# A change to a kernel

A Trainium2 kernel in Tile for eight cores. Each change is traced through the code before it is run; then its result is given, and at the end why.

## The inputs

From the reference program:

~~~python
kernel_name = 'mk_vit_tower_cls_d1_tok_img512_r4_51b2c3'
~~~

The reference program's inputs, by name, type and shape, before any split over the cores:

~~~text
x: bfloat16 [64, 3, 96, 96]
cls_tok: bfloat16 [1, 1, 128]
L0_tok_w: bfloat16 [128, 768]
L0_tok_b: bfloat16 [128]
L0_attn_Wq: bfloat16 [128, 128]
L0_attn_Wk: bfloat16 [128, 128]
L0_attn_Wv: bfloat16 [128, 128]
L0_attn_Wb: bfloat16 [8, 128]
L0_attn_mixing: bfloat16 [8, 128]
L0_attn_Wd: bfloat16 [128, 128]
L0_attn_bd: bfloat16 [128]
L0_ffn_g1: bfloat16 [128, 8]
L0_ffn_g2: bfloat16 [8, 128, 8]
L0_ffn_W1: bfloat16 [8, 8, 128, 256]
L0_ffn_b1: bfloat16 [8, 8, 256]
L0_ffn_W2: bfloat16 [8, 8, 256, 128]
L0_ffn_b2: bfloat16 [8, 8, 128]
~~~

## The kernel

This version passes the check below.

~~~python
import numpy as np
import concourse.bass as bass
import concourse.tile as tile
import ml_dtypes
from concourse import mybir
from concourse.kernels.custom_comms.mesh import tile_mesh_allgather_device
BF = mybir.dt.bfloat16
F32 = mybir.dt.float32
ALU = mybir.AluOpType
ACTF = mybir.ActivationFunctionType
X = mybir.AxisListType.X
L = 37
NB = 8
T = NB * L
TP = 100
NT = 3
NTOK = TP * NT
LAG = 12
NPRE = 5
def input_shard_spec():
    return {"x": (("core_a", "core_b", "hbm"), None, None, None)}
def kernel(tc: tile.TileContext, ins: dict, outs: list) -> None:
    nc = tc.nc
    out = outs[0]
    x = ins["x"]
    consts = np.zeros((128, 128), np.float32)
    consts[:, :128] = np.eye(128)
    ind = np.zeros((2, NTOK), np.float32)
    for t in range(T):
        ind[1 if t % L == 0 else 0, t] = 1.0
    consts_d = nc.inline_tensor(consts.astype(ml_dtypes.bfloat16), name="consts_tab")
    ind_d = nc.inline_tensor(ind.astype(ml_dtypes.bfloat16), name="ind_tab")
    from contextlib import ExitStack
    with ExitStack() as es:
        wp = es.enter_context(tc.sbuf_pool(name="wp", bufs=1))
        sp = es.enter_context(tc.sbuf_pool(name="sp", bufs=1))
        hp = es.enter_context(tc.sbuf_pool(name="hp", bufs=1))
        dp = es.enter_context(tc.tile_pool(name="dp", bufs=1, space=bass.MemoryType.DRAM))
        pp = es.enter_context(tc.psum_pool(name="pp", bufs=1))
        def bank(shape, dtype, name):
            return pp.tile(shape, dtype, name=name, tag="w", bufs=6)
        xs = sp.tile([96, 3, 768], BF, name="xs")
        xv = x.rearrange("b c (k r) w -> c b k (r w)", r=8)
        tokw = sp.tile([128, 768], BF, name="tokw")
        wqk = sp.tile([128, 2, 128], BF, name="wqk")
        wvd_in = sp.tile([128, 2, 128], BF, name="wvd_in")
        nc.scalar.dma_start(out=tokw[:], in_=ins["L0_tok_w"][:, :])
        for c in range(3):
            eng = (nc.sync, nc.scalar, nc.sync)[c]
            for b0 in range(0, 8, 8):
                eng.dma_start(out=xs[:, c, :], in_=xv[c])
        idb = sp.tile([128, 128], BF, name="idb")
        nc.gpsimd.dma_start(out=idb[:], in_=consts_d[:, :])
        mw = sp.tile([16, 128], BF, name="mw")
        nc.gpsimd.dma_start(out=mw[0:8], in_=ins["L0_attn_mixing"][:, :])
        nc.gpsimd.dma_start(out=mw[8:16], in_=ins["L0_attn_Wb"][:, :])
        indt = sp.tile([2, NTOK], BF, name="indt")
        nc.gpsimd.dma_start(out=indt[:], in_=ind_d[:, :])
        bc2 = sp.tile([2, 128], BF, name="bc2")
        nc.gpsimd.dma_start(out=bc2[0:1], in_=ins["L0_tok_b"][None, :])
        nc.gpsimd.dma_start(out=bc2[1:2], in_=ins["cls_tok"][0])
        nc.sync.dma_start(out=wqk[:, 0, :], in_=ins["L0_attn_Wq"][:, :])
        nc.sync.dma_start(out=wqk[:, 1, :], in_=ins["L0_attn_Wk"][:, :])
        nc.scalar.dma_start(out=wvd_in[:, 0, :], in_=ins["L0_attn_Wv"][:, :])
        nc.scalar.dma_start(out=wvd_in[:, 1, :], in_=ins["L0_attn_Wd"][:, :])
        bd = sp.tile([1, 128], BF, name="bd")
        nc.gpsimd.dma_start(out=bd[:], in_=ins["L0_attn_bd"][None, :])
        gtb = sp.tile([128, 72], BF, name="gtb")
        nc.gpsimd.dma_start(out=gtb[:, 0:8], in_=ins["L0_ffn_g1"][:, :])
        nc.gpsimd.dma_start(out=gtb[:, 8:72].rearrange("d (g e) -> d g e", g=8), in_=ins["L0_ffn_g2"].rearrange("g d e -> d g e"))
        b1n = sp.tile([64, 256], BF, name="b1n")
        nc.gpsimd.dma_start(out=b1n[:], in_=ins["L0_ffn_b1"].rearrange("g e h -> (g e) h"))
        b2n = sp.tile([64, 128], BF, name="b2n")
        nc.gpsimd.dma_start(out=b2n[:], in_=ins["L0_ffn_b2"].rearrange("g e h -> (g e) h"))
        w1s, w2s = [], []
        for g in range(8):
            w1s.append(wp.tile([128, 8, 256], BF, name=f"w1_{g}"))
            w2s.append(wp.tile([128, 8, 2, 128], BF, name=f"w2_{g}"))
        nc.scalar.preload_act_table_set("natural_log_exp_and_others")
        ones = sp.tile([1, 128], BF, name="ones")
        nc.vector.memset(ones[:], 1.0)
        epst = sp.tile([128, 1], F32, name="epst")
        nc.vector.memset(epst[:], 1e-5)
        pT = sp.tile([128, 6, NTOK], BF, name="pT")
        nc.vector.memset(pT[:, :, 0:T].rearrange("p k (b l) -> p k b l", l=L)[:, :, :, 0], 0.0)
        nc.vector.memset(pT[:, :, T:], 0.0)
        onesE = sp.tile([128, 2, 2, 16], BF, name="onesE")
        nc.vector.memset(onesE[:], 0.0)
        nc.vector.memset(onesE[:, 0, 0, :], 1.0)
        nc.vector.memset(onesE[:, 1, 1, :], 1.0)
        xnT = sp.tile([128, 7 * L + 64 + 1], BF, name="xnT")
        nc.vector.memset(xnT[:, NTOK:], 0.0)
        AT = sp.tile([128, NB * 8 * L + 4], BF, name="AT")
        nc.vector.memset(AT[:, NB * 8 * L:], 0.0)
        ctxT = sp.tile([128, NTOK], BF, name="ctxT")
        nc.vector.memset(ctxT[:, T:], 0.0)
        vm = sp.tile([128, 2, 4, 4, 2, 16], BF, name="vm")
        nc.vector.memset(vm[:], 0.0)
        yT = sp.tile([128, NTOK], BF, name="yT")
        nc.vector.memset(yT[:, T:], 0.0)
        mine = sp.tile([128, NT, 128], BF, name="mine")
        nc.vector.memset(mine[:], 0.0)
        nc.gpsimd.memset(w1s[0][:, 0, 0:1], 0.0)
        for g in range(8):
            nc.sync.dma_start(out=w1s[g][:], in_=ins["L0_ffn_W1"][g].rearrange("e d h -> d e h"))
            nc.sync.dma_start(out=w2s[g][:], in_=ins["L0_ffn_W2"][g].rearrange("e (p j) d -> p e j d", j=2))
        idf = sp.tile([128, 128], F32, name="idf")
        nid = sp.tile([100, 100], BF, name="nid")
        nc.vector.tensor_copy(idf[:], idb[:])
        nc.vector.tensor_scalar(nid[:], idb[0:100, 0:100], -1.0, None, op0=ALU.mult)
        pw = bank([128, 6, 128], BF, "pw")
        for k in range(6):
            nc.tensor.transpose(pw[:, k, :], tokw[:, k * 128:(k + 1) * 128], idb[:])
        wT = sp.tile([128, 6, 128], BF, name="wT")
        nc.scalar.copy(wT[:], pw[:])
        xr = sp.tile([96, 3, 6, 8, 16], BF, name="xr")
        for c in range(3):
            nc.vector.tensor_copy(xr[:, c], xs[:, c].rearrange("p (i w j) -> p w i j", i=8, w=6))
            pt = bank([128, 6, 96], BF, f"pt{c}")
            for w in range(6):
                nc.tensor.transpose(pt[:, w, :], xr[:, c, w].rearrange("p i j -> p (i j)"), idb[0:96, 0:96])
            ptv = pt.rearrange("p w (b k s) -> p s b k w", b=8, s=2)
            for s in range(2):
                for bh in range(2):
                    bs = slice(bh * 4, bh * 4 + 4)
                    dst = pT[:, c * 2 + s, bh * 4 * L:(bh * 4 + 4) * L].rearrange("p (b l) -> p b l", l=L)[:, :, 1:37].rearrange("p b (k w) -> p b k w", w=6)
                    if s == 0:
                        nc.vector.tensor_copy(dst, ptv[:, s, bs])
                    else:
                        nc.scalar.copy(dst, ptv[:, s, bs])
        h_ps = pp.tile([TP, NT, 128], F32, name="h_ps", tag="h", bufs=1)
        first = True
        for k in range(6):
            for j in range(NT):
                nc.tensor.matmul(h_ps[:, j, :], lhsT=pT[:, k, j::NT], rhs=wT[:, k, :], start=first, stop=False, skip_group_check=True)
                first = False
        for j in range(NT):
            nc.tensor.matmul(h_ps[:, j, :], lhsT=indt[:, j::NT], rhs=bc2[:], start=False, stop=True, skip_group_check=True)
        pm = bank([128, 16], BF, "pm")
        nc.tensor.transpose(pm[:], mw[:], idb[0:16, 0:16])
        mwT = sp.tile([128, 16], F32, name="mwT")
        nc.vector.tensor_scalar(mwT[:], pm[:], 0.25, None, op0=ALU.mult)
        wkm = sp.tile([128, 8, 128], BF, name="wkm")
        for h in range(8):
            nc.vector.tensor_scalar(wkm[:, h, :], wqk[:, 1, :], mwT[:, h:h + 1], None, op0=ALU.mult)
        M = sp.tile([128, 8, 128], BF, name="M")
        for i in range(2):
            pM = bank([128, 4, 128], F32, f"pM{i}")
            nc.tensor.matmul(pM[:], lhsT=wqk[:, 0, :], rhs=wkm[:, i * 4:(i + 1) * 4, :], start=True, stop=True)
            nc.scalar.copy(M[:, i * 4:(i + 1) * 4, :], pM[:])
        wvd = sp.tile([128, 2, 128], BF, name="wvd")
        pv = bank([128, 2, 128], BF, "pv")
        nc.tensor.transpose(pv[:, 0, :], wvd_in[:, 0, :], idb[:])
        nc.tensor.transpose(pv[:, 1, :], wvd_in[:, 1, :], idb[:])
        nc.scalar.copy(wvd[:], pv[:])
        def layernorm(outs_, name, mid=None):
            st = sp.tile([TP, NT, 6], F32, name=name + "st")
            mv = sp.tile([TP, NT, 2], F32, name=name + "mv")
            lv = sp.tile([TP, NT], F32, name=name + "lv")
            rs = sp.tile([TP, NT], F32, name=name + "rs")
            for j in range(NT):
                nc.vector.bn_stats(st[:, j, :], h_ps[:, j, :])
                nc.vector.bn_aggr(mv[:, j, :], st[:, j, :])
            nc.scalar.activation(lv[:], mv[:, :, 1], ACTF.Ln, bias=epst[0:TP, :])
            nc.scalar.activation(rs[:], lv[:], ACTF.Exp, scale=-0.5)
            if mid is not None:
                mid()
            for j in range(NT):
                nc.vector.tensor_scalar(outs_[:, j, :], h_ps[:, j, :], mv[:, j, 0:1], rs[:, j:j + 1], op0=ALU.subtract, op1=ALU.mult)
        xn = sp.tile([TP, NT, 128], BF, name="xn")
        layernorm(xn, "l1")
        pxt = bank([128, NT, TP], BF, "pxt")
        for j in range(NT):
            nc.tensor.transpose(pxt[:, j, :], xn[:, j, :], idb[0:TP, 0:TP])
        nc.vector.tensor_copy(xnT[:, 0:NTOK].rearrange("p (t j) -> p j t", j=NT), pxt[:])
        ATv = AT[:, 0:NB * 8 * L].rearrange("p (b h l) -> p b h l", b=NB, h=8)
        for h in range(8):
            pA = bank([128, T], F32, f"pA{h}")
            nc.tensor.matmul(pA[:], lhsT=M[:, h, :], rhs=xnT[:, 0:T], start=True, stop=True)
            pAv = pA.rearrange("p (b l) -> p b l", b=NB)
            if h % 2 == 0:
                nc.vector.tensor_scalar(ATv[:, :, h, :], pAv, mwT[:, 8 + h:9 + h], None, op0=ALU.add)
            else:
                nc.scalar.activation(ATv[:, :, h, :], pAv, ACTF.Identity, bias=mwT[:, 8 + h:9 + h])
        gt = sp.tile([128, 72], F32, name="gt")
        nc.gpsimd.tensor_copy(gt[:], gtb[:])
        pb = bank([128, 2, 64], BF, "pb")
        b1v = b1n.rearrange("e (p j) -> e j p", j=2)
        for j in range(2):
            nc.tensor.transpose(pb[:, j, :], b1v[:, j, :], idb[0:64, 0:64])
        b1T = sp.tile([128, 2, 64], F32, name="b1T")
        nc.scalar.copy(b1T[:], pb[:])
        for j in range(NT):
            nc.tensor.matmul(h_ps[:, j, :], lhsT=ones[:, 0:TP], rhs=bd[:], start=False, stop=False, skip_group_check=True)
        pvv = bank([128, 4, 128], F32, "pvv")
        for b in range(8):
            o = 64 * (b % 2)
            nc.tensor.matmul(pvv[o:o + 64, b // 2, :], lhsT=xnT[:, b * L:b * L + 64], rhs=wvd[:, 0, :], start=True, stop=True, tile_position=(0, o))
        mxs, PTs = [], []
        pSs, pSTs = [], []
        for i in range(4):
            pS = bank([100, 6, L], F32, f"pS{i}")
            for q in range(6):
                b, ch = 2 * i + q // 3, q % 3
                o = b * 8 * L + ch * 100
                nc.tensor.matmul(pS[:, q, :], lhsT=AT[:, o:o + 100], rhs=xnT[:, b * L:(b + 1) * L], start=True, stop=True)
            mx = sp.tile([100, 6], BF, name=f"mx{i}")
            nc.vector.tensor_reduce(mx[:], pS[:], axis=X, op=ALU.max)
            mxs.append(mx)
        pvw = pvv.rearrange("p i (h two c) -> p i h two c", two=2, c=16)
        nc.scalar.copy(vm[:, 0, :, :, 0, :], pvw[:, :, :, 0, :])
        nc.scalar.copy(vm[:, 1, :, :, 1, :], pvw[:, :, :, 1, :])
        pCD = [pp.tile([128, 2, 4, L], F32, name="pCD0", tag="y", bufs=1), bank([128, 2, 4, L], F32, "pCD1")]
        for i in range(4):
            pST = bank([128, 8 * L], F32, f"pST{i}")
            for u in range(2):
                b, o = 2 * i + u, 64 * u
                nc.tensor.matmul(pST[o:o + 64, :], lhsT=xnT[:, b * L:b * L + 64], rhs=AT[:, b * 8 * L:(b + 1) * 8 * L], start=True, stop=False, tile_position=(0, o), skip_group_check=True)
            for u in range(2):
                o = 64 * u
                for ch in range(3):
                    n = 100 if ch < 2 else 96
                    nc.tensor.matmul(pST[o:o + 64, ch * 100:ch * 100 + n], lhsT=mxs[i][:, u * 3 + ch:u * 3 + ch + 1].to_broadcast([100, 64]), rhs=nid[:, 0:n], start=False, stop=ch == 2, tile_position=(0, o), skip_group_check=True)
            PT = sp.tile([128, 8, L], BF, name=f"PT{i}")
            nc.scalar.activation(PT[:], pST.rearrange("p (h l) -> p h l", h=8), ACTF.Exp)
            PTs.append(PT)
        for i in range(4):
            for which in (1, 0):
                for hq in range(4):
                    for par in range(2):
                        for u in range(2):
                            o = 64 * u
                            lt = (vm[o:o + L, par, i, hq] if which == 0 else onesE[o:o + L, par]).rearrange("p a c -> p (a c)")
                            nc.tensor.matmul(pCD[u][32 * hq:32 * hq + 32, which, i, :], lhsT=lt, rhs=PTs[i][o:o + L, 2 * hq + par, :],
                                             start=par == 0, stop=par == 1, tile_position=(o, 32 * hq), skip_group_check=True)
        ctv = ctxT[:, 0:T].rearrange("p (i u l) -> p u i l", u=2, l=L)
        for u in range(2):
            rD = sp.tile([128, 4, L], F32, name=f"rD{u}")
            lD = sp.tile([128, 4, L], F32, name=f"lD{u}")
            nc.scalar.activation(lD[:], pCD[u][:, 1], ACTF.Ln)
            nc.scalar.activation(rD[:], lD[:], ACTF.Exp, scale=-1.0)
            nc.vector.tensor_tensor(ctv[:, u], pCD[u][:, 0], rD[:], op=ALU.mult)
        for j in range(NT):
            nc.tensor.matmul(h_ps[:, j, :], lhsT=ctxT[:, j:NTOK:NT], rhs=wvd[:, 1, :], start=False, stop=True, skip_group_check=True)
        xf = sp.tile([TP, NT, 128], F32, name="xf")
        layernorm(xf, "l2")
        pxf = bank([128, NT, TP], F32, "pxf")
        for j in range(NT):
            nc.tensor.transpose(pxf[:, j, :], xf[:, j, :], idf[0:TP, 0:TP])
        xfT = sp.tile([128, NTOK], F32, name="xfT")
        xtT = sp.tile([128, NTOK], BF, name="xtT")
        nc.vector.tensor_copy(xfT[:], pxf.rearrange("p j t -> p (j t)"))
        nc.scalar.copy(xtT.rearrange("p (t j) -> p j t", j=NT), pxf[:])
        pl = bank([TP, NT, 72], F32, "pl")
        for j in range(NT):
            nc.tensor.matmul(pl[:, j, :], lhsT=xfT[:, j * TP:(j + 1) * TP], rhs=gt[:], start=True, stop=True)
        R = NT * 9
        def rt(name, shape=(TP, R, 8)):
            return sp.tile(list(shape), F32, name=name)
        def bc8(ap):
            return ap.unsqueeze(2).to_broadcast([TP, R, 8])
        order = [(g, e) for g in range(8) for e in range(8)]
        hbs = {}
        def layer1(k, dve=True):
            g, e = order[k]
            hb = hp.tile([128, 2, T], BF, name="hb", tag="hb", bufs=LAG + 4)
            hbs[k] = hb
            w1v = w1s[g].rearrange("d e (p j) -> d e j p", j=2)
            for j in range(2):
                z = bank([128, T], F32, "z")
                nc.tensor.matmul(z[:], lhsT=w1v[:, e, j, :], rhs=xtT[:, 0:T], start=True, stop=True)
                bias = b1T[:, j, g * 8 + e:g * 8 + e + 1]
                if dve and j == 1 and e % 2 == 1:
                    nc.vector.tensor_scalar(hb[:, j, :], z[:], bias, 0.0, op0=ALU.add, op1=ALU.max)
                else:
                    nc.scalar.activation(hb[:, j, :], z[:], ACTF.Relu, bias=bias)
        plv = pl.rearrange("p j (r e) -> p (j r) e", e=8)
        m1, lz, ez, u2, m2, sel, cu, den, rden = rt("m1", (TP, R)), rt("lz"), rt("ez"), rt("u2"), rt("m2", (TP, R)), rt("sel"), rt("cu"), rt("den", (TP, R)), rt("rden", (TP, R))
        nc.vector.tensor_reduce(m1[:], plv, axis=X, op=ALU.max)
        nc.vector.tensor_tensor(lz[:], plv, bc8(m1[:]), op=ALU.subtract)
        nc.scalar.activation(ez[:], lz[:], ACTF.Exp)
        nc.vector.tensor_scalar(u2[:], lz[:], 0.0, -1e30, op0=ALU.is_ge, op1=ALU.mult)
        nc.vector.tensor_tensor(u2[:], u2[:], lz[:], op=ALU.add)
        nc.vector.tensor_reduce(m2[:], u2[:], axis=X, op=ALU.max)
        nc.vector.tensor_tensor(sel[:], lz[:], bc8(m2[:]), op=ALU.is_ge)
        nc.vector.tensor_tensor(cu[:], sel[:], ez[:], op=ALU.mult)
        nc.vector.tensor_reduce(den[:], cu[:], axis=X, op=ALU.add)
        nc.vector.reciprocal(rden[:], den[:])
        c1 = rt("c1", (TP, NT, 8))
        cv = cu.rearrange("p (j r) e -> p j r e", j=NT)
        rv = rden.rearrange("p (j r) -> p j r", j=NT)
        nc.vector.tensor_tensor(c1[:], cv[:, :, 0, :], rv[:, :, 0:1].to_broadcast([TP, NT, 8]), op=ALU.mult)
        nc.vector.tensor_tensor(c1[:], c1[:], rv[:, :, 1:9], op=ALU.mult)
        cg = sp.tile([TP, NT, 8, 8], BF, name="cg")
        for j in range(NT):
            nc.vector.tensor_tensor(cg[:, j], cv[:, j, 1:9, :], c1[:, j].unsqueeze(2).to_broadcast([TP, 8, 8]), op=ALU.mult)
        for k in range(NPRE):
            layer1(k, dve=False)
        pcT = bank([64, NT, TP], BF, "pcT")
        for j in range(NT):
            nc.tensor.transpose(pcT[:, j, :], cg[:, j].rearrange("p g e -> p (g e)"), idb[0:TP, 0:TP])
        cT = sp.tile([64, NTOK], BF, name="cT")
        nc.vector.tensor_copy(cT.rearrange("p (t j) -> p j t", j=NT), pcT[:])
        cd = dp.tile([64, T], BF, name="cd")
        nc.sync.dma_start(out=cd[:], in_=cT[:, 0:T])
        cbc = []
        for g in range(8):
            cb = wp.tile([128, 8, T], BF, name=f"cb{g}")
            nc.sync.dma_start(out=cb[:], in_=cd[g * 8:(g + 1) * 8, :].partition_broadcast(128))
            cbc.append(cb)
        y_ps = pp.tile([128, T], F32, name="y_ps", tag="y", bufs=1)
        nc.tensor.matmul(y_ps[:], lhsT=b2n[:], rhs=cT[:, 0:T], start=True, stop=False, skip_group_check=True)
        def layer2(k):
            g, e = order[k]
            hb = hbs.pop(k)
            hg = hp.tile([128, 2, T], BF, name="hg", tag="hg", bufs=4)
            cb = cbc[g][:, e, :]
            if e % 2 == 0:
                nc.vector.tensor_tensor(hg[:], hb[:], cb.unsqueeze(1).to_broadcast([128, 2, T]), op=ALU.mult)
            else:
                nc.gpsimd.tensor_tensor(hg[:, 0, :], hb[:, 0, :], cb, op=ALU.mult)
                nc.vector.tensor_tensor(hg[:, 1, :], hb[:, 1, :], cb, op=ALU.mult)
            for j in (1, 0):
                nc.tensor.matmul(y_ps[:], lhsT=w2s[g][:, e, j, :], rhs=hg[:, j, :], start=False, stop=k == 63 and j == 0, skip_group_check=True)
        for k in range(NPRE, 64 + LAG):
            if k < 64:
                layer1(k)
            if k >= LAG:
                layer2(k - LAG)
        nc.vector.tensor_copy(yT[:, 0:T], y_ps[:])
        for j in range(NT):
            nc.tensor.matmul(h_ps[:, j, :], lhsT=yT[:, j:NTOK:NT], rhs=idb[:], start=False, stop=True, skip_group_check=True)
        nc.vector.tensor_copy(mine[0:TP], h_ps[:])
        every = wp.tile([128, 8, NT * 128], BF, name="every")
        tile_mesh_allgather_device(tc, every[:], mine.rearrange("p j d -> p (j d)"), "R p f -> S p R f", replica_groups=[list(range(8))])
        ov = out.rearrange("(r b) l d -> r (b l) d", r=8)
        n = T // NT
        nc.sync.dma_start(out=ov[:, 0:n * NT, :].rearrange("r (p j) d -> p r (j d)", j=NT), in_=every[0:n])
        nc.scalar.dma_start(out=ov[:, n * NT:T, :].rearrange("r (p j) d -> p r (j d)", p=1), in_=every[n:n + 1, :, 0:(T - n * NT) * 128])
~~~

## The check

Each version is built for the chip and then run in the instruction-level simulator with its race detector on. The run must end, and the outputs must be finite and agree with the reference within bounds. A version can fail by a data race, a semaphore race, a deadlock, NaN or inf, wrong values, a read of memory that it has not written, or a refusal by the build. The simulator fills memory that was never written with NaN and refuses most reads of bytes that still belong to an earlier tile. Tile gives a tile its slot at its first write; tiles of one tag take their slots in the order in which the code first writes them, while other ready work may be reordered; a deadlock over slots is found when the kernel is built. The race detector takes semaphore waits and drains, with what follows from them, as order. Queue order serves between TensorE's matmuls and transposes, except in the row-tile case below; on another engine it does not order a compute instruction's write after an earlier compute instruction's read, whatever the distance. It also counts as data races, when nothing orders them, two engines on one PSUM bank and 32-partition quadrant, reads included; two matmuls from different row tiles of one tiling mode into one bank and quadrant; and two Pool instructions in which different Q7 cores both read or both write the same 16 partitions, the cores being counted from each operand's start partition. A wait on an engine's compute instruction covers its earlier compute instructions. Most reads of SBUF or PSUM bytes last written under another tensor's name are refused, padding included.

## Change 1, to the kernel above

~~~diff
--- before.py
+++ after.py
@@ -6,6 +6,9 @@
 from concourse.kernels.custom_comms.mesh import tile_mesh_allgather_device
 BF = mybir.dt.bfloat16
 F32 = mybir.dt.float32
+F16 = mybir.dt.float16
+I32 = mybir.dt.int32
+ENG = mybir.EngineType
 ALU = mybir.AluOpType
 ACTF = mybir.ActivationFunctionType
 X = mybir.AxisListType.X
@@ -15,8 +18,8 @@
 TP = 100
 NT = 3
 NTOK = TP * NT
-LAG = 12
-NPRE = 5
+PEG = 2
+LAG = 2
 def input_shard_spec():
     return {"x": (("core_a", "core_b", "hbm"), None, None, None)}
 def kernel(tc: tile.TileContext, ins: dict, outs: list) -> None:
@@ -29,14 +32,23 @@
     for t in range(T):
         ind[1 if t % L == 0 else 0, t] = 1.0
     consts_d = nc.inline_tensor(consts.astype(ml_dtypes.bfloat16), name="consts_tab")
+    uc = np.ones((128, 3 * TP), np.float32)
+    uc[:TP, :TP] = np.triu(np.ones((TP, TP)), 1) - 1000.0 * np.eye(TP)
+    io = np.zeros((128, 304), np.float32)
+    io[:, 0:300] = np.arange(300)[None, :] - 1000.0
+    for t in range(NT):
+        io[:, 300 + t] = np.arange(128) + 100 * t - 1000.0
+    uc_d = nc.inline_tensor(uc.astype(ml_dtypes.bfloat16), name="uc_tab")
+    io_d = nc.inline_tensor(io.astype(np.float16), name="io_tab")
     ind_d = nc.inline_tensor(ind.astype(ml_dtypes.bfloat16), name="ind_tab")
     from contextlib import ExitStack
     with ExitStack() as es:
         wp = es.enter_context(tc.sbuf_pool(name="wp", bufs=1))
-        sp = es.enter_context(tc.sbuf_pool(name="sp", bufs=1))
-        hp = es.enter_context(tc.sbuf_pool(name="hp", bufs=1))
+        front = ExitStack()
         dp = es.enter_context(tc.tile_pool(name="dp", bufs=1, space=bass.MemoryType.DRAM))
-        pp = es.enter_context(tc.psum_pool(name="pp", bufs=1))
+        ph = es.enter_context(tc.psum_pool(name="ph", bufs=1))
+        sp = front.enter_context(tc.sbuf_pool(name="sp", bufs=1))
+        pp = front.enter_context(tc.psum_pool(name="pp", bufs=1))
         def bank(shape, dtype, name):
             return pp.tile(shape, dtype, name=name, tag="w", bufs=6)
         xs = sp.tile([96, 3, 768], BF, name="xs")
@@ -49,7 +61,7 @@
             eng = (nc.sync, nc.scalar, nc.sync)[c]
             for b0 in range(0, 8, 8):
                 eng.dma_start(out=xs[:, c, :], in_=xv[c])
-        idb = sp.tile([128, 128], BF, name="idb")
+        idb = wp.tile([128, 128], BF, name="idb")
         nc.gpsimd.dma_start(out=idb[:], in_=consts_d[:, :])
         mw = sp.tile([16, 128], BF, name="mw")
         nc.gpsimd.dma_start(out=mw[0:8], in_=ins["L0_attn_mixing"][:, :])
@@ -65,13 +77,15 @@
         nc.scalar.dma_start(out=wvd_in[:, 1, :], in_=ins["L0_attn_Wd"][:, :])
         bd = sp.tile([1, 128], BF, name="bd")
         nc.gpsimd.dma_start(out=bd[:], in_=ins["L0_attn_bd"][None, :])
-        gtb = sp.tile([128, 72], BF, name="gtb")
+        gtb = wp.tile([128, 72], BF, name="gtb")
         nc.gpsimd.dma_start(out=gtb[:, 0:8], in_=ins["L0_ffn_g1"][:, :])
         nc.gpsimd.dma_start(out=gtb[:, 8:72].rearrange("d (g e) -> d g e", g=8), in_=ins["L0_ffn_g2"].rearrange("g d e -> d g e"))
-        b1n = sp.tile([64, 256], BF, name="b1n")
-        nc.gpsimd.dma_start(out=b1n[:], in_=ins["L0_ffn_b1"].rearrange("g e h -> (g e) h"))
-        b2n = sp.tile([64, 128], BF, name="b2n")
+        b2n = wp.tile([64, 128], BF, name="b2n")
         nc.gpsimd.dma_start(out=b2n[:], in_=ins["L0_ffn_b2"].rearrange("g e h -> (g e) h"))
+        uct = wp.tile([128, 3 * TP], BF, name="uct")
+        nc.gpsimd.dma_start(out=uct[:], in_=uc_d[:, :])
+        iot = wp.tile([128, 304], F16, name="iot")
+        nc.gpsimd.dma_start(out=iot[:], in_=io_d[:, :])
         w1s, w2s = [], []
         for g in range(8):
             w1s.append(wp.tile([128, 8, 256], BF, name=f"w1_{g}"))
@@ -96,11 +110,22 @@
         nc.vector.memset(ctxT[:, T:], 0.0)
         vm = sp.tile([128, 2, 4, 4, 2, 16], BF, name="vm")
         nc.vector.memset(vm[:], 0.0)
-        yT = sp.tile([128, NTOK], BF, name="yT")
-        nc.vector.memset(yT[:, T:], 0.0)
-        mine = sp.tile([128, NT, 128], BF, name="mine")
+        mine = wp.tile([128, NT, 128], BF, name="mine")
         nc.vector.memset(mine[:], 0.0)
         nc.gpsimd.memset(w1s[0][:, 0, 0:1], 0.0)
+        cg = wp.tile([TP, NT, 128], BF, name="cg")
+        nc.gpsimd.memset(cg[:], 0.0)
+        cTs = wp.tile([8, 8, NTOK], BF, name="cTs")
+        nc.gpsimd.memset(cTs[:], 0.0)
+        b1z = wp.tile([128, 64 * 256], BF, name="b1z")
+        nc.gpsimd.memset(b1z[:], 0.0)
+        nc.gpsimd.dma_start(out=b1z[0:1, :], in_=ins["L0_ffn_b1"].rearrange("g e h -> (g e h)").unsqueeze(0))
+        XgT = wp.tile([128, 8, NTOK], BF, name="XgT")
+        nc.gpsimd.memset(XgT[:], 0.0)
+        Ysb = wp.tile([128, 8, NTOK], BF, name="Ysb")
+        nc.gpsimd.memset(Ysb[:], 0.0)
+        cbp = wp.tile([128, PEG, 8, NTOK], BF, name="cbp")
+        nc.gpsimd.memset(cbp[:], 0.0)
         for g in range(8):
             nc.sync.dma_start(out=w1s[g][:], in_=ins["L0_ffn_W1"][g].rearrange("e d h -> d e h"))
             nc.sync.dma_start(out=w2s[g][:], in_=ins["L0_ffn_W2"][g].rearrange("e (p j) d -> p e j d", j=2))
@@ -128,7 +153,7 @@
                         nc.vector.tensor_copy(dst, ptv[:, s, bs])
                     else:
                         nc.scalar.copy(dst, ptv[:, s, bs])
-        h_ps = pp.tile([TP, NT, 128], F32, name="h_ps", tag="h", bufs=1)
+        h_ps = ph.tile([TP, NT, 128], F32, name="h_ps", tag="h", bufs=1)
         first = True
         for k in range(6):
             for j in range(NT):
@@ -184,12 +209,6 @@
                 nc.scalar.activation(ATv[:, :, h, :], pAv, ACTF.Identity, bias=mwT[:, 8 + h:9 + h])
         gt = sp.tile([128, 72], F32, name="gt")
         nc.gpsimd.tensor_copy(gt[:], gtb[:])
-        pb = bank([128, 2, 64], BF, "pb")
-        b1v = b1n.rearrange("e (p j) -> e j p", j=2)
-        for j in range(2):
-            nc.tensor.transpose(pb[:, j, :], b1v[:, j, :], idb[0:64, 0:64])
-        b1T = sp.tile([128, 2, 64], F32, name="b1T")
-        nc.scalar.copy(b1T[:], pb[:])
         for j in range(NT):
             nc.tensor.matmul(h_ps[:, j, :], lhsT=ones[:, 0:TP], rhs=bd[:], start=False, stop=False, skip_group_check=True)
         pvv = bank([128, 4, 128], F32, "pvv")
@@ -248,41 +267,45 @@
         for j in range(NT):
             nc.tensor.transpose(pxf[:, j, :], xf[:, j, :], idf[0:TP, 0:TP])
         xfT = sp.tile([128, NTOK], F32, name="xfT")
-        xtT = sp.tile([128, NTOK], BF, name="xtT")
         nc.vector.tensor_copy(xfT[:], pxf.rearrange("p j t -> p (j t)"))
-        nc.scalar.copy(xtT.rearrange("p (t j) -> p j t", j=NT), pxf[:])
+        xb = wp.tile([TP, NT, 128], BF, name="xb")
+        nc.gpsimd.tensor_copy(xb[:], xf[:])
         pl = bank([TP, NT, 72], F32, "pl")
         for j in range(NT):
             nc.tensor.matmul(pl[:, j, :], lhsT=xfT[:, j * TP:(j + 1) * TP], rhs=gt[:], start=True, stop=True)
         R = NT * 9
-        def rt(name, shape=(TP, R, 8)):
-            return sp.tile(list(shape), F32, name=name)
-        def bc8(ap):
-            return ap.unsqueeze(2).to_broadcast([TP, R, 8])
-        order = [(g, e) for g in range(8) for e in range(8)]
-        hbs = {}
-        def layer1(k, dve=True):
-            g, e = order[k]
-            hb = hp.tile([128, 2, T], BF, name="hb", tag="hb", bufs=LAG + 4)
-            hbs[k] = hb
-            w1v = w1s[g].rearrange("d e (p j) -> d e j p", j=2)
-            for j in range(2):
-                z = bank([128, T], F32, "z")
-                nc.tensor.matmul(z[:], lhsT=w1v[:, e, j, :], rhs=xtT[:, 0:T], start=True, stop=True)
-                bias = b1T[:, j, g * 8 + e:g * 8 + e + 1]
-                if dve and j == 1 and e % 2 == 1:
-                    nc.vector.tensor_scalar(hb[:, j, :], z[:], bias, 0.0, op0=ALU.add, op1=ALU.max)
-                else:
-                    nc.scalar.activation(hb[:, j, :], z[:], ACTF.Relu, bias=bias)
+        def rt(name, shape=(TP, R, 8), dt=F32):
+            return sp.tile(list(shape), dt, name=name)
+        def bcl(ap, n):
+            return ap.unsqueeze(2).to_broadcast([TP, n, 8])
+        plg = pl[:, :, 0:8]
+        g1m, glz, gu, g2m = rt("g1m", (TP, NT)), rt("glz", (TP, NT, 8)), rt("gu", (TP, NT, 8)), rt("g2m", (TP, NT))
+        selg = wp.tile([TP, NT, 8], BF, name="selg")
+        nc.vector.tensor_reduce(g1m[:], plg, axis=X, op=ALU.max)
+        nc.vector.tensor_tensor(glz[:], plg, bcl(g1m[:], NT), op=ALU.subtract)
+        nc.vector.tensor_scalar(gu[:], glz[:], 0.0, -1e30, op0=ALU.is_ge, op1=ALU.mult)
+        nc.vector.tensor_tensor(gu[:], gu[:], glz[:], op=ALU.add)
+        nc.vector.tensor_reduce(g2m[:], gu[:], axis=X, op=ALU.max)
+        nc.vector.tensor_tensor(selg[:], glz[:], bcl(g2m[:], NT), op=ALU.is_ge)
+        ppos = bank([TP, 4, 8], F32, "ppos")
+        for j in range(NT):
+            for i in range(j + 1):
+                nc.tensor.matmul(ppos[:, j, :], lhsT=uct[0:TP, 0:TP] if i == j else uct[0:TP, TP:2 * TP], rhs=selg[:, i, :], start=i == 0, stop=i == j, skip_group_check=True)
+        for i in range(NT):
+            nc.tensor.matmul(ppos[:, 3, :], lhsT=uct[0:TP, TP:2 * TP], rhs=selg[:, i, :], start=i == 0, stop=i == NT - 1, skip_group_check=True)
+        posP = wp.tile([TP, NT, 8], F32, name="posP")
+        cntI = wp.tile([1, 8], I32, name="cntI")
+        nc.vector.tensor_scalar(cntI[:], ppos[0:1, 3, :], 4.0, None, op0=ALU.max)
+        nc.vector.tensor_copy(posP[:], ppos[:, 0:3, :])
         plv = pl.rearrange("p j (r e) -> p (j r) e", e=8)
         m1, lz, ez, u2, m2, sel, cu, den, rden = rt("m1", (TP, R)), rt("lz"), rt("ez"), rt("u2"), rt("m2", (TP, R)), rt("sel"), rt("cu"), rt("den", (TP, R)), rt("rden", (TP, R))
         nc.vector.tensor_reduce(m1[:], plv, axis=X, op=ALU.max)
-        nc.vector.tensor_tensor(lz[:], plv, bc8(m1[:]), op=ALU.subtract)
+        nc.vector.tensor_tensor(lz[:], plv, bcl(m1[:], R), op=ALU.subtract)
         nc.scalar.activation(ez[:], lz[:], ACTF.Exp)
         nc.vector.tensor_scalar(u2[:], lz[:], 0.0, -1e30, op0=ALU.is_ge, op1=ALU.mult)
         nc.vector.tensor_tensor(u2[:], u2[:], lz[:], op=ALU.add)
         nc.vector.tensor_reduce(m2[:], u2[:], axis=X, op=ALU.max)
-        nc.vector.tensor_tensor(sel[:], lz[:], bc8(m2[:]), op=ALU.is_ge)
+        nc.vector.tensor_tensor(sel[:], lz[:], bcl(m2[:], R), op=ALU.is_ge)
         nc.vector.tensor_tensor(cu[:], sel[:], ez[:], op=ALU.mult)
         nc.vector.tensor_reduce(den[:], cu[:], axis=X, op=ALU.add)
         nc.vector.reciprocal(rden[:], den[:])
@@ -291,47 +314,131 @@
         rv = rden.rearrange("p (j r) -> p j r", j=NT)
         nc.vector.tensor_tensor(c1[:], cv[:, :, 0, :], rv[:, :, 0:1].to_broadcast([TP, NT, 8]), op=ALU.mult)
         nc.vector.tensor_tensor(c1[:], c1[:], rv[:, :, 1:9], op=ALU.mult)
-        cg = sp.tile([TP, NT, 8, 8], BF, name="cg")
-        for j in range(NT):
-            nc.vector.tensor_tensor(cg[:, j], cv[:, j, 1:9, :], c1[:, j].unsqueeze(2).to_broadcast([TP, 8, 8]), op=ALU.mult)
-        for k in range(NPRE):
-            layer1(k, dve=False)
-        pcT = bank([64, NT, TP], BF, "pcT")
-        for j in range(NT):
-            nc.tensor.transpose(pcT[:, j, :], cg[:, j].rearrange("p g e -> p (g e)"), idb[0:TP, 0:TP])
-        cT = sp.tile([64, NTOK], BF, name="cT")
-        nc.vector.tensor_copy(cT.rearrange("p (t j) -> p j t", j=NT), pcT[:])
-        cd = dp.tile([64, T], BF, name="cd")
-        nc.sync.dma_start(out=cd[:], in_=cT[:, 0:T])
-        cbc = []
+        for j in range(NT):
+            nc.vector.tensor_tensor(cg[:, j, 0:64].rearrange("p (g e) -> p g e", g=8), cv[:, j, 1:9, :], c1[:, j].unsqueeze(2).to_broadcast([TP, 8, 8]), op=ALU.mult)
+        front.close()
+        hp = es.enter_context(tc.sbuf_pool(name="hp", bufs=1))
+        pz = es.enter_context(tc.psum_pool(name="pz", bufs=1))
+        def misc(shape, dtype, name):
+            return pz.tile(shape, dtype, name=name, tag="m", bufs=2)
+        regs = {}
+        for eng, e in ((ENG.PE, nc.tensor), (ENG.Activation, nc.scalar), (ENG.DVE, nc.vector)):
+            _, vals = nc.values_load_multi_w_load_instructions(cntI[0:1, 0:8], engines=[eng], min_val=4, max_val=NTOK,
+                                                               skip_runtime_bounds_check_because="counts of at most 300 tokens, at least 4 by the max")
+            for q in range(2):
+                rs = [e.shape_register(q * 4 + i) for i in range(4)]
+                e.move_shape(rs, [[(1, vals[q * 4 + i])] for i in range(4)])
+                for i in range(4):
+                    regs[eng, "n", q * 4 + i] = rs[i]
+                if eng == ENG.Activation:
+                    for base, step, key in ((8, 512, "z"), (16, NTOK, "h")):
+                        rs = [e.shape_register(base + q * 4 + i) for i in range(4)]
+                        e.move_shape(rs, [[(1, vals[q * 4 + i]), (step, 2)] for i in range(4)])
+                        for i in range(4):
+                            regs[eng, key, q * 4 + i] = rs[i]
+        def rP(ap, g):
+            return ap.shape_from_register(regs[ENG.PE, "n", g])
+        def rA(ap, g, key="n"):
+            return ap.shape_from_register(regs[ENG.Activation, key, g])
+        def rV(ap, g):
+            return ap.shape_from_register(regs[ENG.DVE, "n", g])
+        pb = hp.tile([TP, 8, NTOK], F16, name="pb")
+        D = hp.tile([TP, 8, NT, NTOK], BF, name="D")
+        cd = dp.tile([8, 8, NTOK], BF, name="cd")
         for g in range(8):
-            cb = wp.tile([128, 8, T], BF, name=f"cb{g}")
-            nc.sync.dma_start(out=cb[:], in_=cd[g * 8:(g + 1) * 8, :].partition_broadcast(128))
-            cbc.append(cb)
-        y_ps = pp.tile([128, T], F32, name="y_ps", tag="y", bufs=1)
-        nc.tensor.matmul(y_ps[:], lhsT=b2n[:], rhs=cT[:, 0:T], start=True, stop=False, skip_group_check=True)
+            for j in range(NT):
+                nc.vector.tensor_scalar(rV(D[:, g, j, :], g), rV(iot[0:TP, 0:NTOK], g), posP[:, j, g:g + 1], None, op0=ALU.is_equal)
+            px = misc([128, NTOK], F32, "px")
+            for j in range(NT):
+                nc.tensor.matmul(rP(px[:], g), lhsT=xb[:, j, :], rhs=rP(D[:, g, j, :], g), start=j == 0, stop=j == NT - 1)
+            nc.scalar.activation(rA(XgT[:, g, :], g), rA(px[:], g), ACTF.Copy)
+            if g < PEG:
+                for e2 in range(4):
+                    pc = pz.tile([128, 2, 512], F32, name="pc", tag="z", bufs=2)
+                    for i in range(2):
+                        c = 8 * g + e2 * 2 + i
+                        for j in range(NT):
+                            nc.tensor.matmul(rP(pc[:, i, 0:NTOK], g), lhsT=cg[:, j, c:c + 1].to_broadcast([TP, 128]), rhs=rP(D[:, g, j, :], g), start=j == 0, stop=j == NT - 1)
+                    nc.scalar.activation(rA(cbp[:, g, e2 * 2:e2 * 2 + 2, :], g, "h"), rA(pc[:, :, 0:NTOK], g, "z"), ACTF.Copy)
+            else:
+                pg = misc([72, NTOK], F32, "pg")
+                for j in range(NT):
+                    nc.tensor.matmul(rP(pg[:], g), lhsT=cg[:, j, 8 * g:8 * g + 72], rhs=rP(D[:, g, j, :], g), start=j == 0, stop=j == NT - 1)
+                nc.scalar.activation(rA(cTs[:, g, :], g), rA(pg[0:8, :], g), ACTF.Copy)
+        nc.sync.dma_start(out=cd[:, PEG:8, :], in_=cTs[:, PEG:8, :])
+        cbs = [cbp[:, g] for g in range(PEG)]
+        for g in range(PEG, 8):
+            cb = hp.tile([128, 8, NTOK], BF, name="cb", tag="cb", bufs=4)
+            nc.sync.dma_start(out=cb[:], in_=cd[:, g, :].partition_broadcast(128))
+            cbs.append(cb)
+        for g in range(8):
+            pq = misc([TP, NTOK], F32, "pq")
+            for j in range(NT):
+                nc.tensor.matmul(pq[:, j * TP:NTOK], lhsT=selg[:, j, g:g + 1].to_broadcast([TP, TP]), rhs=uct[0:TP, 0:NTOK - j * TP], start=j == 0, stop=j == NT - 1, skip_group_check=True)
+            nc.scalar.copy(pb[:, g, :], pq[:])
+        iof = wp.tile([128, NT], F32, name="iof")
+        nc.vector.tensor_copy(iof[:], iot[:, 300:303])
+        pcT = misc([64, NT, TP], BF, "pcT")
+        for j in range(NT):
+            nc.tensor.transpose(pcT[:, j, :], cg[:, j, 0:64], idb[0:TP, 0:TP])
+        cT = hp.tile([64, NT, TP], BF, name="cT")
+        nc.vector.tensor_copy(cT[:], pcT[:])
+        for j in range(NT):
+            nc.tensor.matmul(h_ps[:, j, :], lhsT=cT[:, j, :], rhs=b2n[:], start=False, stop=True, skip_group_check=True)
+        Xes, hs, ys = {}, {}, {}
+        def gate(g):
+            Xe = hp.tile([128, 8, NTOK], BF, name="Xe", tag="Xe", bufs=2)
+            Xes[g] = Xe
+            def part(eng, a, b):
+                eng.tensor_tensor(Xe[:, a:b, :], XgT[:, g, :].unsqueeze(1).to_broadcast([128, b - a, NTOK]), cbs[g][:, a:b, :], op=ALU.mult)
+            part(nc.gpsimd, 6, 7)
+            part(nc.vector, 0, 3)
+            part(nc.gpsimd, 7, 8)
+            part(nc.vector, 3, 6)
+        def layer1(k):
+            g, e = k // 8, k % 8
+            z = pz.tile([128, 2, 512], F32, name="z", tag="z", bufs=2)
+            w1v = w1s[g].rearrange("d e (p j) -> d e j p", j=2)
+            bv = b1z[:, (g * 8 + e) * 256:(g * 8 + e + 1) * 256].rearrange("k (p j) -> k j p", j=2)
+            for j in range(2):
+                nc.tensor.matmul(rP(z[:, j, 0:NTOK], g), lhsT=bv[:, j, :], rhs=rP(cbs[g][:, e, :], g), start=True, stop=False, skip_group_check=True)
+                nc.tensor.matmul(rP(z[:, j, 0:NTOK], g), lhsT=w1v[:, e, j, :], rhs=rP(Xes[g][:, e, :], g), start=False, stop=True, skip_group_check=True)
+            h = hp.tile([128, 2, NTOK], BF, name="h", tag="h", bufs=6)
+            hs[k] = h
+            nc.scalar.activation(rA(h[:], g, "h"), rA(z[:, :, 0:NTOK], g, "z"), ACTF.Relu)
         def layer2(k):
-            g, e = order[k]
-            hb = hbs.pop(k)
-            hg = hp.tile([128, 2, T], BF, name="hg", tag="hg", bufs=4)
-            cb = cbc[g][:, e, :]
-            if e % 2 == 0:
-                nc.vector.tensor_tensor(hg[:], hb[:], cb.unsqueeze(1).to_broadcast([128, 2, T]), op=ALU.mult)
-            else:
-                nc.gpsimd.tensor_tensor(hg[:, 0, :], hb[:, 0, :], cb, op=ALU.mult)
-                nc.vector.tensor_tensor(hg[:, 1, :], hb[:, 1, :], cb, op=ALU.mult)
-            for j in (1, 0):
-                nc.tensor.matmul(y_ps[:], lhsT=w2s[g][:, e, j, :], rhs=hg[:, j, :], start=False, stop=k == 63 and j == 0, skip_group_check=True)
-        for k in range(NPRE, 64 + LAG):
+            g, e = k // 8, k % 8
+            if e == 0:
+                ys[g] = pz.tile([128, NTOK], F32, name="yg", tag="y", bufs=1)
+            h = hs.pop(k)
+            for j in range(2):
+                nc.tensor.matmul(rP(ys[g][:], g), lhsT=w2s[g][:, e, j, :], rhs=rP(h[:, j, :], g), start=e == 0 and j == 0, stop=e == 7 and j == 1, skip_group_check=True)
+            if e == 7:
+                nc.scalar.activation(rA(Ysb[:, g, :], g), rA(ys[g][:], g), ACTF.Copy)
+        def combine(g):
+            pY = misc([TP, NT, 128], BF, "pY")
+            for t in range(NT):
+                nc.tensor.transpose(pY[:, t, :], Ysb[:, g, t * TP:(t + 1) * TP], idb[:])
+            Yt = hp.tile([TP, NT, 128], BF, name="Yt", tag="Yt", bufs=2)
+            nc.vector.tensor_copy(Yt[:], pY[:])
+            for t in range(NT):
+                DT = hp.tile([TP, NTOK], BF, name="DT", tag="DT", bufs=6)
+                nc.vector.tensor_scalar(DT[:], pb[:, g, :], iof[0:TP, t:t + 1], None, op0=ALU.is_equal)
+                for j in range(NT):
+                    nc.tensor.matmul(h_ps[:, j, :], lhsT=DT[:, j * TP:(j + 1) * TP], rhs=Yt[:, t, :], start=False, stop=True, skip_group_check=True)
+        gate(0)
+        for k in range(64 + LAG):
             if k < 64:
+                if k % 8 == 4 and k // 8 < 7:
+                    gate(k // 8 + 1)
                 layer1(k)
             if k >= LAG:
                 layer2(k - LAG)
-        nc.vector.tensor_copy(yT[:, 0:T], y_ps[:])
-        for j in range(NT):
-            nc.tensor.matmul(h_ps[:, j, :], lhsT=yT[:, j:NTOK:NT], rhs=idb[:], start=False, stop=True, skip_group_check=True)
+            if k >= 8 + LAG + 1 and (k - LAG - 1) % 8 == 0:
+                combine((k - LAG - 1) // 8 - 1)
+        combine(7)
         nc.vector.tensor_copy(mine[0:TP], h_ps[:])
-        every = wp.tile([128, 8, NT * 128], BF, name="every")
+        every = hp.tile([128, 8, NT * 128], BF, name="every")
         tile_mesh_allgather_device(tc, every[:], mine.rearrange("p j d -> p (j d)"), "R p f -> S p R f", replica_groups=[list(range(8))])
         ov = out.rearrange("(r b) l d -> r (b l) d", r=8)
         n = T // NT
~~~

### Trace

1. The hunks in order.
- Constants: F16, I32, ENG and PEG=2 are new; LAG becomes 2; NPRE goes.
- Tables: `uc` (strict upper triangle, −1000 diagonal, ones) and `io` (slot numbers minus 1000).
- Pools: `sp` and `pp` move into `front`; `ph` holds `h_ps`; `idb`, `gtb`, `b2n`, `mine` go to `wp`.
- New buffers: `uct`, `iot`, `cTs`, `b1z`, `XgT`, `Ysb`, `cbp`; `cg` goes from `sp` to `wp`.
- `b1T`, `yT` and `xtT` go; `xb`, `selg`, `ppos`, `posP`, `cntI` come.
- `front.close()`, then `hp`, `pz` (tags m 2, z 2, y 1), counts loaded into registers of PE, ACT and DVE.
- Dispatch through `D`, gather of gates through `cd`/`cb`, a per-group expert loop, and `combine`.

2. PSUM banks. The front has w 6 + y 1 in `pp` and h 1 in `ph`: 8. Afterwards, a `[128, 2, 512]` F32 tile is 4096 B, two banks, so z takes 4, m 2, y 1, h 1: 8 again. Each matmul names `z[:, j, 0:NTOK]` or `pc[:, i, 0:NTOK]`, 1200 B inside one bank. This fits exactly.

3. SBUF, after the close. `wp`: weights 65536, `b1z` 32768, `cbp` 9600, three of 4800 (`cTs`, `XgT`, `Ysb`), and about 4.4 KB small: near 126.7 KB. `hp`: `pb` 4800, `D` 14400, `cb` 19200, `Xe` 9600, `h` 7200, `DT` 3600, `every` 6144, `Yt` 1536, `cT` 600: 67080. The sum, about 194 KB, leaves some 19 KB below the usable 208 KiB given by the Trainium skill's SBUF page. The front's `sp` is of smaller size than `hp`.

4. Does anything after `front.close()` use a closed tile? The later names are `idb`, `uct`, `iot`, `selg`, `posP`, `cntI`, `cg`, `xb`, `b2n`, `b1z`, `cTs`, `XgT`, `Ysb`, `cbp`, weights and `mine`, all `wp`, plus `h_ps` in `ph`. `xf`, `gt`, `pl` and `ppos` have their last reads before it. No stale name remains.

5. Are the positions right? For one group, `ppos[:, j, :]` adds full counts of tiles i<j through the ones block and the strict triangle for i=j. A selected token gets rank−1000, an unselected one a rank from 0 to 300. `iot` runs −1000 to −701, so only selected tokens match. −1000 is 125·8, exact in bf16; all are exact in F16. Index 3 holds the total on every partition, so `ppos[0:1, 3, :]` is the count. Each j begins with `start=True` in the shared bank, but earlier groups are already complete and cleared bits leave data alone.

6. Do the four pad tokens upset this? They are (98, j=2) and (99, all j). They have finite logits and are counted, hence at most 300 slots, matching max_val. A tie in all logits merely selects all groups. The count is floored at 4; surplus slots have no match and give zero columns.

7. Register-sized writes leave tails. Which full-width reads meet them? `gate` reads all 300 columns of `XgT[:, g, :]` and `cbs[g]`. `XgT`, `cbp` and `cTs` were zeroed by `nc.gpsimd.memset`, and the `cd` store covers `cTs[:, PEG:8, :]`. `combine` transposes all of `Ysb[:, g, ...]`, also zeroed. `D`, `px`, `pc`, `pg`, `z`, `h` and `ys` are read only through `rP`/`rA` with the same n. `cd[:, 0:2]` is unwritten, and the reads start at g=2. No NaN-filled byte is touched.

8. Shape strides. For ACT "z" the shape is n by 2 with step 512, equal to `z[:, :, 0:NTOK]`; "h" has step 300, equal to both `h[:]` and `cbp[:, g, e2*2:e2*2+2, :]`. Single ones are n with step 1. PE and DVE use only the latter. ACT uses registers 0 to 23; the limit on shape registers is not printed, and the Trainium skill does not say. Nothing in the code contradicts these indices.

9. Arithmetic of the experts. `cg` column 8g+e gives the gate; `pg` rows 0:8 of 72 are group g, and g=7 reads columns 56:128 of a zero-padded width 128. `cd` is [e, g, slot], its slice broadcast gives `cb[:, e, slot]`. `z` = b1·c + W1(c·x): `b1z` has only row 0 nonzero and c is the same on each row. As c ≥ 0, Relu gives c·relu. Both `bv` and `w1v` split hidden as (p j), and so does `w2s`. b2 arrives through `cT` (K=64) into `h_ps[:, j, :]` with j-major tokens. Rounding is bf16 as before in kind.

10. `combine`: `pq` holds for token column j·100+p its position, with j=0 over 0:300, j=1 over 100:300, j=2 over 200:300. One `start` clears, the rest add. `iof[p, t]` = p+100t−1000, so `DT` maps slot t·100+p to tokens, and `Yt[:, t, :]` holds that slot. `h_ps` accumulates with `start=False` on bits set since the embedding, as the PSUM page of the Trainium skill requires.

11. Could slots deadlock? `cb` has 4 slots for g=2..7; the DMAs for g=6,7 are written before `gate(2)`. The tile for g=6 needs cb 2 released after its gate and eight `layer1` calls. Those depend on cb 2 and Xe(2), not on cb 6, and other ready work may move ahead. Later sync work, the first output store, legitimately follows. Tag m runs px, pg pairs, then eight pq, pcT, pY; each is freed by an ACT or DVE copy. Tag z has eight `pc` then 64 `z`; z 0 needs `Xe(0)` and `cbp`, besides `b1z` and the weights. Tag y: ys[1] at k=10 follows the copy of ys[0] at k=9. `h` has 6 slots against lag 2; Xe(2), made at k=12, waits for Xe(0), last read at k=7. No cycle appears.

12. Loop ends: k=11 calls `combine(0)`, k=59 `combine(6)`, then `combine(7)`. k=65 runs `layer2(63)`. Group 7's gate comes at k=52. All eight groups are covered.

13. Races and engines. Pool's compute touches only SBUF: memsets, the copies to `gt` and `xb`, and gate parts 6:7, 7:8, all from partition 0, so core numbering agrees. Its slices of `Xe` are disjoint from DVE's. PSUM reads by ACT and DVE follow PE writes to the same tile, which Tile serialises. Register-shaped operands keep a full static base view for tracking; how Tile orders the shape moves is not printed. Within `h_ps` all matmuls begin at row 0, so no different row positions meet.

14. Weighed: the riskiest access is the full-width `gate` and transpose read behind register-sized writes; the zeroing memsets of `XgT`, `cTs`, `cbp` and `Ysb` close it. What remains open is builder support for the shape registers. The forecast is that the version passes.

Verdict before the run: it passes the check (chance of passing: 81 in 100).

### Result

The version was refused by the build.

~~~text
AssertionError: this matmul with shape_from_register operands is refused. Verified on hardware, with 128 partitions in rhs and in out at tile_position (0, 0): bf16 without a perf_mode; fp8 DoubleRow / DoubleRowSwInterleave without is_transpose. Got perf_mode=None, rhs dtype bfloat16, 100 partitions in rhs and 128 in out at (0, 0), is_transpose=false on TRN2
~~~

## Trying a fix

The build refuses a bf16 register-shaped matmul at (0, 0) with 100 partitions in `rhs` and 128 in `out`, where 128 are verified for both. The first such call is `px`: `rhs=rP(D[:, g, j, :], g)`, with `D` added as `[TP, 8, NT, NTOK]`, TP = 100. `pc` has the same mismatch; `pg` has 100 in `rhs` and only 72 in `out`. The expert matmuls already have 128 and 128. A repair that keeps the runtime shapes must supply 28 further contraction rows, written and adding zero, and 128 outputs for `pg`. Padding `D`, `xb`, `cg` and `posP` does it while keeping the runtime shapes: position 0 never equals a slot number from -1000 to -701. For `pg`, group 7 reads columns 56:184, so `cg` needs more than 128 columns; 192 suffice.

~~~diff
--- before.py
+++ after.py
@@ -114,5 +114,5 @@
         nc.vector.memset(mine[:], 0.0)
         nc.gpsimd.memset(w1s[0][:, 0, 0:1], 0.0)
-        cg = wp.tile([TP, NT, 128], BF, name="cg")
+        cg = wp.tile([128, NT, 192], BF, name="cg")
         nc.gpsimd.memset(cg[:], 0.0)
         cTs = wp.tile([8, 8, NTOK], BF, name="cTs")
@@ -269,6 +269,7 @@
         xfT = sp.tile([128, NTOK], F32, name="xfT")
         nc.vector.tensor_copy(xfT[:], pxf.rearrange("p j t -> p (j t)"))
-        xb = wp.tile([TP, NT, 128], BF, name="xb")
-        nc.gpsimd.tensor_copy(xb[:], xf[:])
+        xb = wp.tile([128, NT, 128], BF, name="xb")
+        nc.gpsimd.memset(xb[:], 0.0)
+        nc.gpsimd.tensor_copy(xb[0:TP], xf[:])
         pl = bank([TP, NT, 72], F32, "pl")
         for j in range(NT):
@@ -294,8 +295,9 @@
         for i in range(NT):
             nc.tensor.matmul(ppos[:, 3, :], lhsT=uct[0:TP, TP:2 * TP], rhs=selg[:, i, :], start=i == 0, stop=i == NT - 1, skip_group_check=True)
-        posP = wp.tile([TP, NT, 8], F32, name="posP")
+        posP = wp.tile([128, NT, 8], F32, name="posP")
+        nc.vector.memset(posP[:], 0.0)
         cntI = wp.tile([1, 8], I32, name="cntI")
         nc.vector.tensor_scalar(cntI[:], ppos[0:1, 3, :], 4.0, None, op0=ALU.max)
-        nc.vector.tensor_copy(posP[:], ppos[:, 0:3, :])
+        nc.vector.tensor_copy(posP[0:TP], ppos[:, 0:3, :])
         plv = pl.rearrange("p j (r e) -> p (j r) e", e=8)
         m1, lz, ez, u2, m2, sel, cu, den, rden = rt("m1", (TP, R)), rt("lz"), rt("ez"), rt("u2"), rt("m2", (TP, R)), rt("sel"), rt("cu"), rt("den", (TP, R)), rt("rden", (TP, R))
@@ -316,5 +318,5 @@
         nc.vector.tensor_tensor(c1[:], c1[:], rv[:, :, 1:9], op=ALU.mult)
         for j in range(NT):
-            nc.vector.tensor_tensor(cg[:, j, 0:64].rearrange("p (g e) -> p g e", g=8), cv[:, j, 1:9, :], c1[:, j].unsqueeze(2).to_broadcast([TP, 8, 8]), op=ALU.mult)
+            nc.vector.tensor_tensor(cg[0:TP, j, 0:64].rearrange("p (g e) -> p g e", g=8), cv[:, j, 1:9, :], c1[:, j].unsqueeze(2).to_broadcast([TP, 8, 8]), op=ALU.mult)
         front.close()
         hp = es.enter_context(tc.sbuf_pool(name="hp", bufs=1))
@@ -344,9 +346,9 @@
             return ap.shape_from_register(regs[ENG.DVE, "n", g])
         pb = hp.tile([TP, 8, NTOK], F16, name="pb")
-        D = hp.tile([TP, 8, NT, NTOK], BF, name="D")
+        D = hp.tile([128, 8, NT, NTOK], BF, name="D")
         cd = dp.tile([8, 8, NTOK], BF, name="cd")
         for g in range(8):
             for j in range(NT):
-                nc.vector.tensor_scalar(rV(D[:, g, j, :], g), rV(iot[0:TP, 0:NTOK], g), posP[:, j, g:g + 1], None, op0=ALU.is_equal)
+                nc.vector.tensor_scalar(rV(D[:, g, j, :], g), rV(iot[:, 0:NTOK], g), posP[:, j, g:g + 1], None, op0=ALU.is_equal)
             px = misc([128, NTOK], F32, "px")
             for j in range(NT):
@@ -359,10 +361,10 @@
                         c = 8 * g + e2 * 2 + i
                         for j in range(NT):
-                            nc.tensor.matmul(rP(pc[:, i, 0:NTOK], g), lhsT=cg[:, j, c:c + 1].to_broadcast([TP, 128]), rhs=rP(D[:, g, j, :], g), start=j == 0, stop=j == NT - 1)
+                            nc.tensor.matmul(rP(pc[:, i, 0:NTOK], g), lhsT=cg[:, j, c:c + 1].to_broadcast([128, 128]), rhs=rP(D[:, g, j, :], g), start=j == 0, stop=j == NT - 1)
                     nc.scalar.activation(rA(cbp[:, g, e2 * 2:e2 * 2 + 2, :], g, "h"), rA(pc[:, :, 0:NTOK], g, "z"), ACTF.Copy)
             else:
-                pg = misc([72, NTOK], F32, "pg")
+                pg = misc([128, NTOK], F32, "pg")
                 for j in range(NT):
-                    nc.tensor.matmul(rP(pg[:], g), lhsT=cg[:, j, 8 * g:8 * g + 72], rhs=rP(D[:, g, j, :], g), start=j == 0, stop=j == NT - 1)
+                    nc.tensor.matmul(rP(pg[:], g), lhsT=cg[:, j, 8 * g:8 * g + 128], rhs=rP(D[:, g, j, :], g), start=j == 0, stop=j == NT - 1)
                 nc.scalar.activation(rA(cTs[:, g, :], g), rA(pg[0:8, :], g), ACTF.Copy)
         nc.sync.dma_start(out=cd[:, PEG:8, :], in_=cTs[:, PEG:8, :])
@@ -381,5 +383,5 @@
         pcT = misc([64, NT, TP], BF, "pcT")
         for j in range(NT):
-            nc.tensor.transpose(pcT[:, j, :], cg[:, j, 0:64], idb[0:TP, 0:TP])
+            nc.tensor.transpose(pcT[:, j, :], cg[0:TP, j, 0:64], idb[0:TP, 0:TP])
         cT = hp.tile([64, NT, TP], BF, name="cT")
         nc.vector.tensor_copy(cT[:], pcT[:])
~~~

Every register-shaped matmul now has 128 partitions in `rhs` and `out`. The added rows of `xb` and `cg` are zeroed, and those of `D` come out zero, so no NaN enters a sum. Only `cg` grows in bytes, by 384 per partition against some 19 KB left; `pg` stays in one bank. The remaining risk is a fault the refusal hid, such as the 8-partition ACT copy out of `pg` or a race around register-shaped accesses. Chance of passing: 76 in 100.

The patched version passed the check.

The run confirms that the build accepts every register-shaped matmul of the patched version and that its values stay within bounds; the version was not run on a chip. The patch cures the fault for the check and keeps the whole change, giving up 384 bytes per partition for `cg` and adding two zeroing writes that `xb` and `posP` must await. The hunks for `px`, `pc` and `pg` were not tested singly. No further place needs mending.

## Why change 1 failed

The rule comes from the message: the partition bound applies to a bf16 matmul whose operands take their shape from a register. Before the change no operand called `shape_from_register`, so the bound was never in play. Matmuls with fixed shapes are outside it: those of `combine` contract over 100 rows of `DT` and `Yt`, and the check passes with them as they stand.

On a chip. The build refuses this version, so no program exists and nothing reaches a chip.

The trace in hindsight. Of the register-shaped operands step 7 weighed only the free size: it listed "`D`, `px`, `pc`, `pg`, `z`, `h` and `ys` are read only through `rP`/`rA` with the same n". Step 8 then checked strides and register indices and closed on "Nothing in the code contradicts these indices". Neither compared the partition counts of a register-shaped matmul, although step 9 had noted "`pg` rows 0:8 of 72". Step 14 named "builder support for the shape registers" as open and still forecast a pass.

The mismatch could be seen in the printed code: `D` at `[TP, ...]` beside `px` at 128, and `pg` at 72, while the expert matmuls use 128 throughout. That the builder refuses it is stated only by the message.

Step 5's selection logic holds, and the patched version leans on it: the padded rows of `posP` hold 0, which matches no slot number. Step 13's sentence that within `h_ps` all matmuls begin at row 0 holds too, but had no bearing on this refusal.

To carry over. When a change gives matmul operands a register-held shape, check the partition counts of rhs and out of each one: the builder accepts bf16 without a perf_mode only at 128 in both, at tile_position (0, 0).
